# A change to a kernel

A Trainium2 kernel in raw Bass. Each change is traced through the code before it is run; then its result is given, and at the end why.

## The inputs

From the reference program:

~~~python
kernel_name = 'mk_adaln_d1_jaxref_r8_1b26e7'
~~~

The reference program's inputs, by name, type and shape:

~~~text
L0_attn_x: float32 [8, 1024, 128]
L0_attn_ln1_w: float32 [6, 128]
L0_attn_ln1_b: float32 [6, 128]
L0_attn_wq: float32 [6, 128, 128]
L0_attn_wk: float32 [6, 128, 128]
L0_attn_wv: float32 [6, 128, 128]
L0_attn_wo: float32 [6, 128, 128]
L0_attn_bo: float32 [6, 128]
L0_attn_ln2_w: float32 [6, 128]
L0_attn_ln2_b: float32 [6, 128]
L0_attn_w1: float32 [6, 128, 512]
L0_attn_w2: float32 [6, 512, 128]
L0_ffn_w_gate: float32 [352, 128]
L0_ffn_w_up: float32 [352, 128]
L0_ffn_w_down: float32 [128, 352]
L0_c: float32 [8, 128]
L0_wmod: float32 [128, 768]
~~~

## The kernel

This version passes the check below. Parts that the changes do not touch are left out, as marked.

~~~python
from contextlib import ExitStack
import numpy as np
import concourse.bass as bass
from concourse import mybir
F32 = mybir.dt.float32
F16 = mybir.dt.float16
I32 = mybir.dt.int32
ALU = mybir.AluOpType
ACT = mybir.ActivationFunctionType
AX = mybir.AxisListType
P = 128
LN_EPS = 1e-5
# ... lines 13 to 22 left out
def adaln_block(nc, x, ln1_w, ln1_b, wq, wk, wv, wo, bo, ln2_w, ln2_b, w1, w2,
                w_gate, w_up, w_down, cond, wmod, out):
    B, SEQ, D = x.shape
    DEPTH = wq.shape[0]
# ... lines 27 to 29 left out
    HC = HID // P
    T = SEQ // P
    W = T * D
    HALF = W // 2
    TH = T // 2
    PIECES = 2 * HC
    ITEMS = DEPTH * B
# ... lines 37 to 48 left out
    with ctx:
        def sb(name, width, parts=P):
            return ctx.enter_context(nc.sbuf_tensor(name, [parts, width], F32))
        def sem(name):
            return ctx.enter_context(nc.semaphore(name))
# ... lines 54 to 60 stand in the diff
        w1_halves = sb("w1_halves", DEPTH * HID)
        w1_hi = w1_halves[:, 0:DEPTH * HID // 2].bitcast(F16)
        w1_lo = w1_halves[:, DEPTH * HID // 2:DEPTH * HID].bitcast(F16)
        bounds = sb("bounds", 2 * DEPTH)
        row_bounds = sb("row_bounds", P, 2 * DEPTH)
        down_rows = sb("down_rows", 2 * P, 2 * DEPTH)
# ... lines 67 to 79 left out
        norm2_hi, norm2_lo = norm2_halves[:, 0:HALF].bitcast(F16), norm2_halves[:, HALF:W].bitcast(F16)
# ... lines 81 to 88 left out
        bn1, bn2, bn0 = sb("bn1", T * 6), sb("bn2", T * 6), sb("bn0", T * 6)
        mean1, mean2, mean0, row_total, row_gap, row_square = (sb(n, T) for n in ("mean1", "mean2", "mean0", "row_total", "row_gap", "row_square"))
        ve1, ve2, ve0, rstd1, rstd2, rstd0 = (sb(n, T) for n in ("ve1", "ve2", "ve0", "rstd1", "rstd2", "rstd0"))
        nmr2, nmr0 = sb("nmr2", T), sb("nmr0", T)
# ... lines 93 to 96 left out
        f_g, f_x_hat, f_h, f_x_n = (mod_in[:, n * HALF:(n + 1) * HALF] for n in range(4))
# ... lines 98 to 112 left out
        f_turn_bank = [S1[:, n * HALF:n * HALF + IC * P] for n in range(2)]
# ... lines 114 to 117 left out
        def layer_col(kind, layer):
# ... lines 119 to 125 stand in the diff
            sem(n + "_ready") for n in ("wk", "wq", "wv", "wo", "w2"))
        const_steps, identity_ready, mask_ready = (sem(n) for n in ("const_steps", "identity_ready", "mask_ready"))
        cond_exp, cond_steps, cond_silu, cond_turned, cond_ready = (
            sem(n) for n in ("cond_exp", "cond_steps", "cond_silu", "cond_turned", "cond_ready"))
        ln_turned, ln_ready = sem("ln_turned"), sem("ln_ready")
        mod_in_done, mod_in_copied, mod_in_ready = (sem(n) for n in ("mod_in_done", "mod_in_copied", "mod_in_ready"))
        mod_out_done, mod_out_copied, mod_out_steps = (
            sem(n) for n in ("mod_out_done", "mod_out_copied", "mod_out_steps"))
# ... lines 134 to 142 stand in the diff
        t1_done, norm1_t_ready, k_done, q_done = (sem(n) for n in ("t1_done", "norm1_t_ready", "k_done", "q_done"))
        k_max_ready, k_exp_t_ready, k_turned, k_exp_ready, k_rec_ready = (
            sem(n) for n in ("k_max_ready", "k_exp_t_ready", "k_turned", "k_exp_ready", "k_rec_ready"))
        q_max_ready, q_shifted, q_exp_ready, q_sum_ready, q_rec_ready, q_prob_ready, q_turned, q_prob_t_ready = (
            sem(n) for n in ("q_max_ready", "q_shifted", "q_exp_ready", "q_sum_ready", "q_rec_ready",
                             "q_prob_ready", "q_turned", "q_prob_t_ready"))
        z_done, z_n_ready, z_turned, z_t_ready, ctx_done, ctx_t_ready, ctx_o_done, ctx_o_ready = (
            sem(n) for n in ("z_done", "z_n_ready", "z_turned", "z_t_ready", "ctx_done", "ctx_t_ready",
                             "ctx_o_done", "ctx_o_ready"))
        attn_done, x_mid_ready = sem("attn_done"), sem("x_mid_ready")
        bn2_done, mean2_steps, ve2_ready, pow2_done, rstd2_ready, norm2_ready, t2_done, norm2_hi_ready, norm2_t_ready, norm2_lo_ready = (
            sem(n) for n in ("bn2_done", "mean2_steps", "ve2_ready", "pow2_done", "rstd2_ready", "norm2_ready",
                             "t2_done", "norm2_hi_ready", "norm2_t_ready", "norm2_lo_ready"))
        hidden_done, hidden_copied = sem("hidden_done"), sem("hidden_copied")
        hidden_ready = sem("hidden_ready")
        mlp_done = sem("mlp_done")
        f_w_loaded, f_w_padded, f_w_steps, f_w_turned, f_w_ready = (
            sem(n) for n in ("f_w_loaded", "f_w_padded", "f_w_steps", "f_w_turned", "f_w_ready"))
        f_gated, f_x1_ready, f_bn_done, f_mean_steps, f_ve_ready, f_pow_done, f_rstd_ready, f_x_hat_ready, f_h_scaled, f_h_ready = (
# ... lines 162 to 173 left out
        f_down_done, f_scaled, f_out_ready, f_stored = (
            sem(n) for n in ("f_down_done", "f_scaled", "f_out_ready", "f_stored"))
        x_rows = x.rearrange("b (p t) d -> b p (t d)", t=T)
# ... lines 177 to 179 left out
        def _(sp):
            sp.dma_start(cond_s[:, 0:D], cond).then_inc(cond_loaded, 16)
            sp.dma_start(wmod_s, wmod).then_inc(wmod_loaded, 16)
            for n, rows in enumerate((ln1_w, ln1_b, ln2_w, ln2_b)):
                sp.dma_start(ln_rows[n * DEPTH:(n + 1) * DEPTH, :], rows).then_inc(ln_loaded, 16)
            for b in range(2):
                sp.dma_start(x_in[:, b * W:(b + 1) * W], x_rows[b]).then_inc(x_loaded[b], 16)
# ... lines 187 to 194 stand in the diff
                after(sp, q_done, l * B)
                sp.dma_start(wq_s[:, :], wq[bass.ds(l, 1)].rearrange("l f o -> f (l o)")).then_inc(wq_ready, 16)
                after(sp, ctx_done, l * B)
                sp.dma_start(wv_s[:, :], wv[bass.ds(l, 1)].rearrange("l f o -> f (l o)")).then_inc(wv_ready, 16)
                after(sp, ctx_o_done, l * B)
                sp.dma_start(wo_s[:, :], wo[bass.ds(l, 1)].rearrange("l f o -> f (l o)")).then_inc(wo_ready, 16)
# ... lines 201 to 209 stand in the diff
                sp.dma_start(f_w[:, c0:c0 + (IC - 1) * D].rearrange("p (c k) -> p c k", k=D),
# ... lines 211 to 224 stand in the diff
                emit(i, norm=True, first=True, second=True, front=True)
            emit(B - 2, norm=True, first=True, second=True, layer0=True)
            with engine.Fori(B - 1, ITEMS - 1) as i:
                emit(i, norm=True, first=True, second=True)
            emit(ITEMS - 1, norm=True, first=True, second=True, ahead=False)
        def drain(emit, n):
            emit(ITEMS + n, attention=False, norm=n == 0, first=n <= 1, second=True, ahead=False)
        LAG = 5
        def ffn_phases(emit, engine, first):
            for v in range(first, LAG + 1):
                emit(v, range(0, v + 1))
            with engine.Fori(LAG + 1, UNITS) as v:
                emit(v, range(0, LAG + 1))
            for v in range(UNITS, UNITS + LAG):
                emit(v, range(v - UNITS + 1, LAG + 1))
        @block.tensor
        def _(pe):
# ... lines 242 to 256 left out
            def prepare_mod_out(batches):
                for b in batches:
# ... lines 259 to 267 stand in the diff
            def second_mlp(j, tiles):
                for t in tiles:
                    h = t // TH
                    o = mlp[h][:, (t % TH) * D:(t % TH + 1) * D]
                    if t % TH == 0:
# ... lines 273 to 281 left out
            def first_mlp(j, pieces):
                for n in pieces:
# ... lines 284 to 288 left out
                    if n == 0:
                        pe.wait_ge(norm2_t_ready, j + 1)
                    after(pe, hidden_copied, PIECES * j + n - 1)
                    nc.tensor.matmul(ring[n % 2], hi, rows_hi, start=True, stop=False)
                    nc.tensor.matmul(ring[n % 2], lo, rows_hi, start=False, stop=False)
# ... lines 294 to 300 stand in the diff
                    after(pe, q_prob_t_ready, i)
                    for t in range(T):
                        last = nc.tensor.transpose(tile(S0, t), tile(norm1, t), identity[:, :])
                    last.then_inc(t1_done, 1)
                if second:
                    second_mlp(k, range(0, 2))
                if attention:
# ... lines 308 to 310 left out
                    for h in range(2):
                        last = nc.tensor.matmul(S1[:, h * HALF:(h + 1) * HALF], wk_s[:, :],
                                                norm1_t[:, h * HALF:(h + 1) * HALF], start=True, stop=True)
                    last.then_inc(k_done, 1)
                    pe.wait_ge(wq_ready, 16 * (i // B + 1))
# ... lines 316 to 323 stand in the diff
                    pe.wait_ge(k_exp_t_ready, i + 1)
                    for t in range(T):
                        last = nc.tensor.transpose(tile(S1, t), tile(k_exp_t, t), identity[:, :])
                    last.then_inc(k_turned, 1)
                if first:
# ... lines 329 to 335 stand in the diff
                    for t in range(T):
                        last = nc.tensor.matmul(S1[:, 0:D], tile(k_exp, t), tile(norm1, t),
                                                start=(t == 0), stop=(t == T - 1))
                    last.then_inc(z_done, 1)
                if first:
# ... lines 341 to 343 left out
                if attention:
                    pe.wait_ge(z_n_ready, i + 1)
                    nc.tensor.transpose(S1[:, HALF:HALF + D], z_n, identity[:, :]).then_inc(z_turned, 1)
# ... lines 347 to 354 left out
                if first:
                    first_mlp(j, range(3, 4))
                if second:
                    second_mlp(k, range(7, 8))
                if attention:
# ... lines 360 to 367 stand in the diff
                    pe.wait_ge(q_prob_ready, i + 1)
                    for t in range(T):
                        last = nc.tensor.transpose(tile(S0, t), tile(q_prob, t), identity[:, :])
                    last.then_inc(q_turned, 1)
                if first:
                    first_mlp(j, range(6, PIECES))
                if attention:
                    pe.wait_ge(ctx_o_ready, i + 1)
                    pe.wait_ge(q_prob_t_ready, i + 1)
# ... lines 377 to 382 stand in the diff
                        pe.wait_ge(mod_out_copied, B)
                    else:
                        after(pe, hidden_copied, PIECES * m)
                    for t in range(T):
                        last = nc.tensor.transpose(tile(ring_pair, t), tile(norm2, t), identity[:, :])
                    last.then_inc(t2_done, 1)
            phases(emit, pe)
            drain(emit, 0)
            drain(emit, 1)
# ... lines 392 to 413 left out
            def emit_ffn(v, stages):
# ... lines 415 to 451 left out
        def _(act):
# ... lines 453 to 458 left out
            def normalise2(j, tiles):
                for t in tiles:
# ... lines 461 to 463 left out
                    last = act.activation(tile(norm2, t), x_all[:, bass.ds((j % B) * W + t * D, D)], ACT.Identity,
                                          scale=rstd2[:, t:t + 1], bias=nmr2[:, t:t + 1])
                    if t == T - 1:
                        last.then_inc(norm2_ready, 1)
            def copy_hidden(j, pieces):
                for n in pieces:
                    h, c = n // HC, n % HC
                    act.wait_ge(hidden_done, PIECES * j + n + 1)
                    if c == 0:
                        after(act, mlp_done, 2 * (j - 1) + h + 1)
                    act.activation(hidden_t[:, c * W + h * HALF:c * W + (h + 1) * HALF], ring[n % 2],
                                   ACT.Copy).then_inc(hidden_copied, 1)
            def prepare_mod_out(batches):
# ... lines 477 to 488 stand in the diff
                    after(act, q_done, i)
                    act.activation(norm1_t, S0[:, :], ACT.Identity, scale=layer_col(LN1W, i // B),
                                   bias=layer_col(LN1B, i // B)).then_inc(norm1_t_ready, 1)
                if first:
# ... lines 493 to 496 left out
                    act.activation(norm2_hi, ring_pair[:, :], ACT.Identity, scale=layer_col(LN2W, j // B),
                                   bias=layer_col(LN2B, j // B)).then_inc(norm2_hi_ready, 1)
                    act.wait_ge(scales_ready, 1)
                    after(act, norm2_lo_ready, j)
                    act.activation(norm2_t, ring_pair[:, :], ACT.Identity, scale=layer_col(LN2W, j // B),
                                   bias=layer_col(LN2B, j // B)).then_inc(norm2_t_ready, 1)
                if attention:
# ... lines 504 to 506 left out
                    act.activation(k_exp_t, S1[:, :], ACT.Exp, bias=k_neg_max, accum_out=k_sum).then_inc(k_exp_t_ready, 1)
                if norm:
# ... lines 509 to 515 stand in the diff
                    after(act, z_done, i)
                    act.activation(k_exp, S1[:, :], ACT.Copy).then_inc(k_exp_ready, 1)
# ... lines 518 to 520 left out
                if first:
                    copy_hidden(j, range(1, 2))
                if norm:
# ... lines 524 to 532 stand in the diff
                    act.activation(q_prob_t, S0[:, :], ACT.Copy).then_inc(q_prob_t_ready, 1)
                if first:
                    copy_hidden(j, range(6, PIECES))
            phases(emit, act)
            drain(emit, 0)
            def gate_up(u, t):
                act.wait_ge(f_gate_done, TH * u + t + 1)
# ... lines 540 to 542 left out
                act.wait_ge(f_up_done, TH * u + t + 1)
                act.activation(f_up[:, t * INNER:(t + 1) * INNER], f_up_bank[t % 2], ACT.Copy).then_inc(f_up_ready, 1)
            def emit_ffn(v, stages):
# ... lines 546 to 569 left out
                if 3 in stages:
                    act.wait_ge(f_hid_exponent, v - 2)
                    act.activation(f_hid_m, f_hid_m, ACT.Relu, scale=ROUND_MAGIC, bias=minus_magic[:, :]).then_inc(f_hid_magic, 1)
                if 0 in stages:
                    for t in range(TH):
                        if t == 0:
                            act.wait_ge(scales_ready, 1)
                            act.wait_ge(f_rstd_ready, v + 1)
                            after(act, f_h_scaled, v)
# ... lines 579 to 586 stand in the diff
            act.wait_ge(f_w_turned, 3)
# ... lines 588 to 590 left out
            ffn_phases(emit_ffn, act, 1)
        @block.vector
        def _(dve):
            dve.wait_ge(cond_exp, 1)
            nc.vector.tensor_scalar(cond_s[:, 2 * D:3 * D], cond_s[:, D:2 * D], 1.0, None, ALU.add).then_inc(cond_steps, 1)
# ... lines 596 to 606 left out
            def row_stats(src, bn, mean_out, ve, tiles, bn_done, mean_steps, ve_ready, n, sign=1, between=lambda: None):
                count = held(n + 1)
                for t in range(tiles):
                    last = nc.vector.bn_stats(bn[:, 6 * t:6 * t + 6], src(t))
                last.then_inc(bn_done, 1)
                dve.wait_ge(bn_done, count)
                part = bn[:, 0:6 * tiles].rearrange("p (t k) -> p k t", k=6)
                total, gap, square, mean, var = (a[:, 0:tiles] for a in (row_total, row_gap, row_square, mean_out, ve))
                nc.vector.tensor_tensor(total, part[:, 1], part[:, 4], ALU.add).then_inc(mean_steps, 1)
                nc.vector.tensor_tensor(gap, part[:, 1], part[:, 4], ALU.subtract).then_inc(mean_steps, 1)
                nc.vector.scalar_tensor_tensor(out=square, in0=part[:, 2], scalar=D * LN_EPS, in1=part[:, 5],
                                               op0=ALU.add, op1=ALU.add).then_inc(mean_steps, 1)
                between()
                dve.wait_ge(mean_steps, 5 * n + 3)
                nc.vector.tensor_scalar(mean, total, 0.5 * sign, None, ALU.mult).then_inc(mean_steps, 1)
                nc.vector.scalar_tensor_tensor(out=gap, in0=gap, scalar=0.25, in1=gap, op0=ALU.mult, op1=ALU.mult).then_inc(mean_steps, 1)
                dve.wait_ge(mean_steps, 5 * n + 5)
                nc.vector.scalar_tensor_tensor(out=var, in0=square, scalar=1.0 / D, in1=gap,
                                               op0=ALU.mult, op1=ALU.add).then_inc(ve_ready, 1)
            def front_stats(b):
                dve.wait_ge(ln_ready, 1)
# ... lines 628 to 642 stand in the diff
                for t in range(T):
# ... lines 644 to 655 stand in the diff
                row_stats(lambda t: x_all[:, bass.ds((j % B) * W + t * D, D)], bn1, mean1, ve1, T,
                          bn1_done, mean1_steps, ve1_ready, j)
            def normalise1(j):
                dve.wait_ge(rstd1_ready, j + 1)
                after(dve, z_done, j)
                for t in range(T):
# ... lines 662 to 664 left out
            def add_mlp(j, h):
                dve.wait_ge(mlp_done, 2 * j + h + 1)
                xh = x_all[:, bass.ds((j % B) * W + h * HALF, HALF)]
                nc.vector.scalar_tensor_tensor(out=xh, in0=mlp[h][:, :], scalar=ups[:, bass.ds(2 * DEPTH + j // B, 1)], in1=xh,
                                               op0=ALU.mult, op1=ALU.add).then_inc(x_ready, 1)
            def leaky(j, h):
                dve.wait_ge(hidden_copied, PIECES * j + HC * (h + 1))
                part = hidden_t[:, :].rearrange("p (c k) -> p c k", k=W)[:, :, h * HALF:(h + 1) * HALF]
                nc.vector.scalar_tensor_tensor(out=part, in0=part, scalar=LEAKY, in1=part, op0=ALU.mult,
# ... lines 674 to 676 left out
            def prepare_gates():
                dve.wait_ge(mod_out_copied, B)
# ... lines 679 to 685 stand in the diff
                    dve.wait_ge(mod_out_steps, 4 * n + 3)
                    nc.vector.tensor_tensor(size, size, g, ALU.max).then_inc(mod_out_steps, 1)
                    dve.wait_ge(mod_out_steps, 4 * n + 4)
                    nc.vector.scalar_tensor_tensor(out=g, in0=sign, scalar=-1.0, in1=size, op0=ALU.add,
                                                   op1=ALU.mult).then_inc(mod_out_steps, 1)
                    dve.wait_ge(mod_out_steps, 4 * n + 5)
            def prepare_bounds():
                w, b = (ln_cols[:, n * DEPTH:(n + 1) * DEPTH] for n in (LN2W, LN2B))
                sizes = ups[:, 0:2 * DEPTH]
                nc.vector.tensor_scalar(sizes, ln_cols[:, LN2W * DEPTH:(LN2B + 1) * DEPTH], -1.0, None, ALU.mult).then_inc(bound_steps, 1)
                dve.wait_ge(stage_loaded, 16)
                nc.vector.tensor_reduce(bounds[:, DEPTH:2 * DEPTH], stage.rearrange("p (l k) -> p l k", l=DEPTH), AX.X, ALU.max,
                                        apply_absolute_value=True).then_inc(bound_steps, 1)
                dve.wait_ge(bound_steps, 1)
                nc.vector.tensor_tensor(sizes, sizes, ln_cols[:, LN2W * DEPTH:(LN2B + 1) * DEPTH], ALU.max).then_inc(bound_steps, 1)
                dve.wait_ge(bound_steps, 3)
                nc.vector.scalar_tensor_tensor(out=bounds[:, 0:DEPTH], in0=sizes[:, 0:DEPTH], scalar=1.01 * D ** 0.5,
                                               in1=sizes[:, DEPTH:2 * DEPTH], op0=ALU.mult, op1=ALU.add).then_inc(bounds_ready, 1)
            def power_of_two(ap):
                return nc.vector.tensor_scalar(ap.bitcast(I32), ap.bitcast(I32), EXPONENT_BITS, None, ALU.bitwise_and)
            def prepare_downs():
                top = row_bounds[:, 0:1]
                dve.wait_ge(bounds_turned, 1)
                nc.vector.tensor_reduce(top, mlp[0][0:2 * DEPTH, 0:P], AX.X, ALU.max).then_inc(bound_steps, 1)
                dve.wait_ge(bound_steps, 4)
                nc.vector.tensor_scalar(top, top, BOUND_FLOOR, None, ALU.max).then_inc(bound_steps, 1)
                dve.wait_ge(bound_steps, 5)
                nc.vector.tensor_copy(down_rows[:, 0:P], top.to_broadcast((2 * DEPTH, P))).then_inc(bound_steps, 1)
                dve.wait_ge(bound_steps, 6)
                nc.vector.reciprocal(down_rows[:, P:2 * P], down_rows[:, 0:P]).then_inc(bound_steps, 1)
                dve.wait_ge(bound_steps, 7)
                power_of_two(down_rows[:, P:2 * P]).then_inc(downs_ready, 1)
            def prepare_scales():
                dve.wait_ge(downs_done, 1)
                nc.vector.tensor_copy(downs[:, :], mlp[1][:, 0:2 * DEPTH]).then_inc(bound_steps, 1)
                dve.wait_ge(bound_steps, 8)
                nc.vector.reciprocal(ups[:, 0:2 * DEPTH], downs[:, :]).then_inc(bound_steps, 1)
                dve.wait_ge(bound_steps, 9)
                nc.vector.tensor_scalar(ups[:, 0:2 * DEPTH], ups[:, 0:2 * DEPTH], 1.5, None, ALU.mult).then_inc(bound_steps, 1)
                dve.wait_ge(bound_steps, 10)
                power_of_two(ups[:, 0:2 * DEPTH]).then_inc(bound_steps, 1)
                dve.wait_ge(bound_steps, 11)
                nc.vector.scalar_tensor_tensor(out=ups[:, 2 * DEPTH:3 * DEPTH], in0=ups[:, 0:DEPTH],
                                               scalar=1.0 / (ROW_SIZE * WEIGHT_SIZE), in1=ups[:, DEPTH:2 * DEPTH],
                                               op0=ALU.mult, op1=ALU.mult).then_inc(bound_steps, 1)
                for kind in (LN2W, LN2B):
                    col = ln_cols[:, kind * DEPTH:(kind + 1) * DEPTH]
                    nc.vector.scalar_tensor_tensor(out=col, in0=col, scalar=ROW_SIZE, in1=downs[:, 0:DEPTH],
                                                   op0=ALU.mult, op1=ALU.mult).then_inc(bound_steps, 1)
                nc.vector.tensor_scalar(downs[:, DEPTH:2 * DEPTH], downs[:, DEPTH:2 * DEPTH], WEIGHT_SIZE, None,
                                        ALU.mult).then_inc(bound_steps, 1)
                dve.wait_ge(bound_steps, 15)
                nc.vector.tensor_copy(row_bounds[:, 0:1], row_bounds[:, 0:1]).then_inc(scales_ready, 1)
            def prepare_w1():
                dve.wait_ge(scales_ready, 1)
                for l in range(DEPTH):
                    dve.wait_ge(w1_hi_ready, l + 1)
# ... lines 743 to 749 stand in the diff
                    after(dve, k_exp_t_ready, i)
# ... lines 751 to 755 left out
                    nc.vector.tensor_tensor(heads(q_shift), heads(S0[:, :]),
                                            q_max[:, :].unsqueeze(2).to_broadcast((P, GROUPS, DH)),
                                            ALU.subtract).then_inc(q_shifted, 1)
# ... lines 759 to 762 left out
                if attention:
# ... lines 764 to 766 left out
                    nc.vector.tensor_reduce(q_sum[:, :], heads(q_exp), AX.X, ALU.add).then_inc(q_sum_ready, 1)
                    dve.wait_ge(q_sum_ready, i + 1)
                    after(dve, q_prob_ready, i)
# ... lines 770 to 776 stand in the diff
                    dve.wait_ge(k_rec_ready, i + 1)
                    after(dve, z_turned, i)
                    nc.vector.tensor_scalar(z_n, S1[:, 0:D], k_rec, None, ALU.mult).then_inc(z_n_ready, 1)
                if attention:
                    dve.wait_ge(z_turned, i + 1)
                    after(dve, ctx_done, i)
                    nc.vector.tensor_scalar(z_t, S1[:, HALF:HALF + D], layer_col(LN1W, i // B), layer_col(LN1B, i // B),
                                            ALU.mult, ALU.add).then_inc(z_t_ready, 1)
                if attention:
                    dve.wait_ge(ctx_done, i + 1)
                    after(dve, ctx_o_done, i)
                    nc.vector.tensor_tensor(ctx_t, S1[:, 0:D], head_mask[:, :], ALU.mult).then_inc(ctx_t_ready, 1)
                if first:
                    leaky(j, 0)
                if attention:
                    dve.wait_ge(ctx_o_done, i + 1)
# ... lines 793 to 812 stand in the diff
                    nc.vector.tensor_tensor(xi, S1[:, :], xi, ALU.add).then_inc(x_mid_ready, 1)
                    dve.wait_ge(ln_ready, 1)
                    dve.wait_ge(x_mid_ready, i + 1)
# ... lines 816 to 825 stand in the diff
            front_stats(1)
            normalise1(0)
            front_apply(1)
            phases(emit, dve)
            drain(emit, 0)
# ... lines 831 to 871 left out
            def emit_ffn(v, stages):
# ... lines 873 to 885 left out
                if 0 in stages:
# ... lines 887 to 889 left out
                    row_stats(lambda t: x_all[:, bass.ds(v * HALF + t * D, D)], bn0, mean0, ve0, TH,
                              f_bn_done, f_mean_steps, f_ve_ready, v, sign=-1, between=lift_x)
# ... lines 892 to 956 left out
                    block_ties(f_h_inv).then_inc(f_h_scales, 1)
# ... lines 958 to 968 stand in the diff
            pool.memset(head_mask[:, :], 1.0).then_inc(const_steps, 1)
# ... lines 970 to 980 left out
            def root(rstd, ve, tiles, ve_count, rstd_ready):
# ... lines 982 to 1005 stand in the diff
                    pool.wait_ge(q_rec_ready, i + 1)
                    after(pool, q_turned, i)
                    pool.tensor_tensor(q_prob.rearrange("p (g d) -> p g d", d=DH), q_exp.rearrange("p (g d) -> p g d", d=DH),
# ... lines 1009 to 1020 stand in the diff
                pool.memset(f_w[REST:P, c:c + D], 0.0).then_inc(f_w_padded, 1)
            def blocks(ap):
                return ap.rearrange("p (g k) -> p g k", k=FP4_BLOCK)
            def spread(ap, n):
                return ap.unsqueeze(2).to_broadcast((P, n, FP4_BLOCK))
            def tiles(ap):
                return ap.rearrange("p (t d) -> p t d", d=D)
            def rows(u, n):
                return mod_out[:, bass.ds((u // 2) * 4 * D + n * D, D)].unsqueeze(1).to_broadcast((P, TH, D))
            def gate(u):
# ... lines 1031 to 1038 stand in the diff
                if 1 in stages:
                    u = v - 1
                    pool.wait_ge(f_x_scales, 4 * u + 4)
                    pool.tensor_tensor(blocks(f_x_n), blocks(f_h), spread(f_x_inv[:, :], TH * XB), ALU.mult).then_inc(f_x_n_ready, 1)
                if 3 in stages:
                    u = v - 3
                    pool.wait_ge(f_h_scales, 4 * u + 4)
                    after(pool, f_hid_round, u)
                    pool.tensor_tensor(blocks(f_hid_n), blocks(f_hid), spread(f_h_inv[:, :], TH * IB), ALU.mult).then_inc(f_hid_n_ready, 1)
                if 0 in stages:
                    pool.wait_ge(f_ve_ready, v + 1)
                    after(pool, f_x_hat_ready, v)
                    root(rstd0, ve0, TH, v + 1, f_pow_done)
                    pool.wait_ge(f_pow_done, v + 1)
                    pool.tensor_tensor(nmr0[:, 0:TH], mean0[:, 0:TH], rstd0[:, 0:TH], ALU.mult).then_inc(f_rstd_ready, 1)
                if 1 in stages:
                    u = v - 1
                    pool.wait_ge(f_x_round, u + 1)
                    pool.tensor_tensor(blocks(f_x_q), blocks(f_x_q), spread(f_x_scale[:, :], TH * XB), ALU.mult).then_inc(f_x_q_ready, 1)
                if 4 in stages:
                    u = v - 4
                    pool.wait_ge(f_hid_round, u + 1)
                    pool.wait_ge(f_scale_kept, u + 1)
                    pool.tensor_tensor(blocks(f_hid_q), blocks(f_hid_q), spread(f_h_scale[:, :], TH * IB), ALU.mult).then_inc(f_hid_q_ready, 1)
                if 0 in stages:
                    pool.wait_ge(f_x_hat_ready, v + 1)
                    pool.tensor_tensor(tiles(f_h), tiles(f_x_hat), rows(v, 2), ALU.mult).then_inc(f_h_scaled, 1)
                if 5 in stages:
                    u = v - 5
                    pool.wait_ge(f_scaled, u + 1)
# ... lines 1069 to 1077 stand in the diff
def kernel(**inputs):
    import concourse.bacc as bacc
# ... lines 1080 to 1091 left out
~~~

## The check

Each version is built for the chip and then run in the instruction-level simulator with its race detector on. The run must end, and the outputs must be finite and agree with the reference within bounds. A version can fail by a data race, a semaphore race, a deadlock, NaN or inf, wrong values, a read of memory that it has not written, or a refusal by the build. The simulator fills memory that was never written with NaN and refuses most reads of bytes that still belong to an earlier tile.

## Change 1, to the kernel above

~~~diff
--- before.py
+++ after.py
@@ -54,7 +54,7 @@
         def after(eng, semaphore, value):
             if not (isinstance(value, int) and value <= 0):
                 eng.wait_ge(semaphore, value)
-        x_in = sb("x_in", B * W)
+        x_in = sb("x_in", 2 * W)
         x_all = sb("x_all", B * W)
         mod_in = sb("mod_in", B * 2 * D)
         mod_out = sb("mod_out", B * 4 * D)
@@ -119,7 +119,7 @@
             return ln_cols[:, bass.ds(kind * DEPTH + layer, 1)]
         LN1W, LN1B, LN2W, LN2B = range(4)
         x_loaded = [sem(f"x_loaded{b}") for b in range(2)]
-        x_rest_loaded = sem("x_rest_loaded")
+        x_rest_loaded, x_back_loaded = sem("x_rest_loaded"), sem("x_back_loaded")
         cond_loaded, wmod_loaded, ln_loaded, bo_loaded, stage_loaded = (
             sem(n) for n in ("cond_loaded", "wmod_loaded", "ln_loaded", "bo_loaded", "stage_loaded"))
         wk_ready, wq_ready, wv_ready, wo_ready, w2_ready = (
@@ -134,9 +134,9 @@
         bound_steps, bounds_ready, bounds_turned, downs_ready, downs_done, scales_ready, w1_hi_ready, w1_ready = (
             sem(n) for n in ("bound_steps", "bounds_ready", "bounds_turned", "downs_ready", "downs_done", "scales_ready",
                              "w1_hi_ready", "w1_ready"))
-        bn0_done, mean0_steps, ve0_ready, rstd0_ready, centred0 = (
-            sem(n) for n in ("bn0_done", "mean0_steps", "ve0_ready", "rstd0_ready", "centred0"))
-        front_ready = sem("front_ready")
+        bn0_done, mean0_steps, ve0_ready, pow0_done, rstd0_ready, centred0 = (
+            sem(n) for n in ("bn0_done", "mean0_steps", "ve0_ready", "pow0_done", "rstd0_ready", "centred0"))
+        front_hat_ready, front_scaled, front_ready = (sem(n) for n in ("front_hat_ready", "front_scaled", "front_ready"))
         x_ready = sem("x_ready")
         bn1_done, mean1_steps, ve1_ready, rstd1_ready, norm1_ready = (
             sem(n) for n in ("bn1_done", "mean1_steps", "ve1_ready", "rstd1_ready", "norm1_ready"))
@@ -187,8 +187,6 @@
             sp.dma_start(stage.rearrange("p (l k) -> p l k", l=DEPTH), w1.rearrange("l f h -> f l h")).then_inc(stage_loaded, 16)
             bo_src = bo.rearrange("l o -> (l o)").rearrange("(a k) -> a k", a=1)
             sp.dma_start(bo_rows[:, :], bo_src.to_broadcast((P, DEPTH * D))).then_inc(bo_loaded, 16)
-            for b in range(2, B):
-                sp.dma_start(x_in[:, b * W:(b + 1) * W], x_rows[b]).then_inc(x_rest_loaded, 16)
             def load_layer(l):
                 after(sp, k_done, l * B)
                 sp.dma_start(wk_s[:, :], wk[bass.ds(l, 1)].rearrange("l f o -> f (l o)")).then_inc(wk_ready, 16)
@@ -201,9 +199,21 @@
                 after(sp, mlp_done, l * B * 2)
                 sp.dma_start(w2_s[:, :].rearrange("p (c o) -> p c o", c=HC),
                              w2[bass.ds(l, 1)].rearrange("l (c p) o -> p (l c) o", p=P)).then_inc(w2_ready, 16)
+            def load_x(b):
+                return sp.dma_start(x_in[:, bass.ds((b % 2) * W, W)], x_rows[bass.ds(b, 1)].rearrange("b p k -> p (b k)"))
             load_layer(0)
+            sp.wait_ge(front_ready, 1)
+            load_x(2).then_inc(x_rest_loaded, 16)
+            for b in range(3, B):
+                sp.wait_ge(x_rest_loaded, 16 * (b - 2))
+                sp.wait_ge(front_ready, b - 1)
+                load_x(b).then_inc(x_rest_loaded, 16)
             with sp.Fori(1, DEPTH) as l:
                 load_layer(l)
+            sp.wait_ge(front_ready, B)
+            load_x(0).then_inc(x_back_loaded, 16)
+            sp.wait_ge(x_back_loaded, 16)
+            load_x(1).then_inc(x_back_loaded, 16)
             sp.wait_ge(attn_done, ITEMS)
             for n, wt in enumerate((w_gate, w_up)):
                 c0 = n * IC * D
@@ -211,14 +221,22 @@
                              wt[0:(IC - 1) * P, :].rearrange("(c p) k -> p c k", p=P)).then_inc(f_w_loaded, 16)
                 sp.dma_start(f_w[0:REST, c0 + (IC - 1) * D:c0 + IC * D], wt[(IC - 1) * P:INNER, :]).then_inc(f_w_loaded, 16)
             sp.dma_start(f_w[:, 2 * IC * D:WCOLS], w_down).then_inc(f_w_loaded, 16)
-            with sp.Fori(0, B) as b:
+            def store(b):
                 sp.wait_ge(f_out_ready, 2 * b + 2)
                 sp.dma_start(out_rows[bass.ds(b, 1)].rearrange("b p k -> p (b k)"),
                              x_all[:, bass.ds(b * W, W)]).then_inc(f_stored, 16)
+            for b in range(2, B):
+                sp.wait_ge(x_back_loaded, 16 * b)
+                sp.wait_ge(f_x1_ready, 2 * (b - 1))
+                load_x(b).then_inc(x_back_loaded, 16)
+                if b >= 4:
+                    store(b - 4)
+            for b in range(B - 4, B):
+                store(b)
             sp.wait_ge(f_stored, 16 * B)
         def phases(emit, engine):
-            emit(0, front=True, prepare=True)
-            emit(1, norm=True, front=True)
+            emit(0, front=True, prepare=1)
+            emit(1, norm=True, front=True, prepare=2)
             emit(2, norm=True, first=True, front=True)
             emit(3, norm=True, first=True, second=True, front=True)
             with engine.Fori(4, B - 2) as i:
@@ -259,9 +277,10 @@
                     after(pe, mod_out_copied, b - 1)
                     nc.tensor.matmul(ring[b % 2], tile(cond_b, b), wmod_s[:, 2 * D:6 * D],
                                      start=True, stop=True).then_inc(mod_out_done, 1)
-            def prepare_scales():
+            def prepare_bounds():
                 pe.wait_ge(bounds_ready, 1)
                 nc.tensor.transpose(mlp[0][0:2 * DEPTH, 0:P], bounds[:, :], identity[:, :]).then_inc(bounds_turned, 1)
+            def prepare_downs():
                 pe.wait_ge(downs_ready, 1)
                 nc.tensor.matmul(mlp[1][:, 0:2 * DEPTH], down_rows[:, P:2 * P], identity[0:2 * DEPTH, 0:2 * DEPTH],
                                  start=True, stop=True).then_inc(downs_done, 1)
@@ -294,7 +313,7 @@
                     pe.wait_ge(w1_ready, DEPTH)
                     pe.wait_ge(norm2_lo_ready, j + 1)
                     nc.tensor.matmul(ring[n % 2], hi, rows_lo, start=False, stop=True).then_inc(hidden_done, 1)
-            def emit(i, attention=True, norm=False, first=False, second=False, ahead=True, front=False, layer0=False, prepare=False):
+            def emit(i, attention=True, norm=False, first=False, second=False, ahead=True, front=False, layer0=False, prepare=0):
                 m, j, k = i - 1, i - 2, i - 3
                 if attention:
                     pe.wait_ge(norm1_ready, i + 1)
@@ -316,8 +335,10 @@
                     for t in range(T):
                         last = nc.tensor.matmul(tile(S0, t), tile(norm1_t, t), wq_s[:, :], start=True, stop=True)
                     last.then_inc(q_done, 1)
-                if prepare:
+                if prepare == 1:
                     prepare_mod_out(range(0, B // 2))
+                if prepare == 2:
+                    prepare_downs()
                 if second:
                     second_mlp(k, range(2, 4))
                 if attention:
@@ -329,7 +350,7 @@
                     first_mlp(j, range(0, 1))
                 if second:
                     second_mlp(k, range(4, 5))
-                if prepare:
+                if prepare == 1:
                     prepare_mod_out(range(B // 2, B))
                 if attention:
                     pe.wait_ge(k_exp_ready, i + 1)
@@ -360,8 +381,6 @@
                     pe.wait_ge(ctx_t_ready, i + 1)
                     pe.wait_ge(wo_ready, 16 * (i // B + 1))
                     nc.tensor.matmul(S1[:, HALF:HALF + D], ctx_t, wo_s[:, :], start=True, stop=True).then_inc(ctx_o_done, 1)
-                if prepare:
-                    prepare_scales()
                 if first:
                     first_mlp(j, range(4, 6))
                 if attention:
@@ -377,6 +396,8 @@
                     for t in range(T):
                         last = nc.tensor.matmul(tile(S1, t), tile(q_prob_t, t), ctx_o, start=True, stop=True)
                     last.then_inc(attn_done, 1)
+                if prepare == 1:
+                    prepare_bounds()
                 if norm:
                     pe.wait_ge(norm2_ready, m + 1)
                     if isinstance(m, int) and m == 0:
@@ -477,12 +498,20 @@
                 for b in batches:
                     act.wait_ge(mod_out_done, b + 1)
                     act.activation(mod_out[:, b * 4 * D:(b + 1) * 4 * D], ring[b % 2], ACT.Copy).then_inc(mod_out_copied, 1)
+            def front_hat(b):
+                for t in range(T):
+                    if t == 0:
+                        act.wait_ge(ln_ready, 1)
+                        act.wait_ge(rstd0_ready, b + 1)
+                    last = act.activation(x_all[:, bass.ds(b * W + t * D, D)], x_in[:, bass.ds((b % 2) * W + t * D, D)], ACT.Identity,
+                                          scale=rstd0[:, t:t + 1], bias=nmr0[:, t:t + 1])
+                last.then_inc(front_hat_ready, 1)
             def prepare_w1():
                 act.wait_ge(scales_ready, 1)
                 for l in range(DEPTH):
                     act.activation(w1_hi[:, l * HID:(l + 1) * HID], stage[:, l * HID:(l + 1) * HID], ACT.Copy,
                                    scale=downs[:, DEPTH + l:DEPTH + l + 1]).then_inc(w1_hi_ready, 1)
-            def emit(i, attention=True, norm=False, first=False, second=False, ahead=True, front=False, layer0=False, prepare=False):
+            def emit(i, attention=True, norm=False, first=False, second=False, ahead=True, front=False, layer0=False, prepare=0):
                 m, j = i - 1, i - 2
                 if attention:
                     act.wait_ge(t1_done, i + 1)
@@ -509,7 +538,7 @@
                     normalise2(m, range(0, 4))
                 if first:
                     copy_hidden(j, range(0, 1))
-                if prepare:
+                if prepare == 1:
                     prepare_mod_out(range(0, B // 2))
                 if attention:
                     act.wait_ge(k_turned, i + 1)
@@ -524,9 +553,12 @@
                     normalise2(m, range(4, T))
                 if first:
                     copy_hidden(j, range(2, 6))
-                if prepare:
+                if prepare == 1:
                     prepare_mod_out(range(B // 2, B))
+                if prepare == 2:
                     prepare_w1()
+                if front:
+                    front_hat(i + 2)
                 if attention:
                     act.wait_ge(q_turned, i + 1)
                     after(act, attn_done, i)
@@ -579,8 +611,8 @@
                         last = act.activation(f_x_hat[:, t * D:(t + 1) * D], x_all[:, bass.ds(v * HALF + t * D, D)], ACT.Identity,
                                               scale=rstd0[:, t:t + 1], bias=nmr0[:, t:t + 1])
                     last.then_inc(f_x_hat_ready, 1)
+            drain(emit, 1)
             emit_ffn(0, range(0, 1))
-            drain(emit, 1)
             for n in range(2):
                 act.wait_ge(f_w_turned, n + 1)
                 act.activation(f_wt[:, n * INNER:(n + 1) * INNER], S0[:, n * HALF:n * HALF + INNER], ACT.Copy).then_inc(f_w_ready, 1)
@@ -628,15 +660,16 @@
                 if isinstance(b, int) and b < 2:
                     dve.wait_ge(x_loaded[b], 16)
                 else:
-                    dve.wait_ge(x_rest_loaded, 16 * (B - 2))
+                    dve.wait_ge(x_rest_loaded, 16 * (b - 1))
                 after(dve, rstd0_ready, b)
-                row_stats(lambda t: x_in[:, bass.ds(b * W + t * D, D)], bn0, mean0, ve0, T, bn0_done, mean0_steps, ve0_ready, b)
+                row_stats(lambda t: x_in[:, bass.ds((b % 2) * W + t * D, D)], bn0, mean0, ve0, T, bn0_done, mean0_steps, ve0_ready, b,
+                          sign=-1)
             def front_apply(b):
                 for t in range(T):
                     last = nc.vector.scalar_tensor_tensor(
                         out=x_all[:, bass.ds(b * W + t * D, D)], in0=x_in[:, bass.ds(b * W + t * D, D)],
                         scalar=mean0[:, t:t + 1], in1=mod_in[:, bass.ds(b * 2 * D + D, D)],
-                        op0=ALU.subtract, op1=ALU.mult)
+                        op0=ALU.add, op1=ALU.mult)
                 last.then_inc(centred0, 1)
                 dve.wait_ge(centred0, b + 1)
                 dve.wait_ge(rstd0_ready, b + 1)
@@ -644,12 +677,11 @@
                     last = nc.vector.scalar_tensor_tensor(
                         out=x_all[:, bass.ds(b * W + t * D, D)], in0=x_all[:, bass.ds(b * W + t * D, D)],
                         scalar=rstd0[:, t:t + 1], in1=mod_in[:, bass.ds(b * 2 * D, D)], op0=ALU.mult, op1=ALU.add)
-                    if t % TH == TH - 1:
-                        last.then_inc(front_ready, 1)
+                last.then_inc(front_ready, 1)
             def stats1(j, layer0):
                 dve.wait_ge(ln_ready, 1)
                 if layer0:
-                    dve.wait_ge(front_ready, 2 * (j + 1))
+                    dve.wait_ge(front_ready, j + 1)
                 else:
                     dve.wait_ge(x_ready, 2 * (j - B + 1))
                 after(dve, rstd1_ready, j)
@@ -679,7 +711,7 @@
                 mo = mod_out[:, :].rearrange("p (b k) -> p b k", b=B)
                 nc.vector.tensor_scalar(mo[:, :, 2 * D:3 * D], mo[:, :, 2 * D:3 * D], 1.0, None, ALU.add).then_inc(mod_out_steps, 1)
                 for n, g in enumerate((mo[:, :, 0:D], mo[:, :, 3 * D:4 * D])):
-                    size = norm2.rearrange("p (b k) -> p b k", b=B)
+                    size = norm2_t.rearrange("p (b k) -> p b k", b=B)
                     sign = norm2_halves.rearrange("p (b k) -> p b k", b=B)
                     nc.vector.tensor_scalar(size, g, -1.0, GATE_FLOOR, ALU.mult, ALU.max).then_inc(mod_out_steps, 1)
                     nc.vector.tensor_scalar(sign, g, 0.0, 2.0, ALU.is_ge, ALU.mult).then_inc(mod_out_steps, 1)
@@ -743,7 +775,7 @@
                     nc.vector.scalar_tensor_tensor(out=w1_lo[:, l * HID:(l + 1) * HID], in0=stage[:, l * HID:(l + 1) * HID],
                                                    scalar=downs[:, DEPTH + l:DEPTH + l + 1], in1=w1_hi[:, l * HID:(l + 1) * HID],
                                                    op0=ALU.mult, op1=ALU.subtract).then_inc(w1_ready, 1)
-            def emit(i, attention=True, norm=False, first=False, second=False, ahead=True, front=False, layer0=False, prepare=False):
+            def emit(i, attention=True, norm=False, first=False, second=False, ahead=True, front=False, layer0=False, prepare=0):
                 j, k = i - 2, i - 3
                 if attention:
                     dve.wait_ge(k_done, i + 1)
@@ -770,7 +802,7 @@
                     nc.vector.reciprocal(q_rec[:, :], q_sum[:, :]).then_inc(q_rec_ready, 1)
                 if front:
                     front_stats(i + 2)
-                if prepare:
+                if prepare == 1:
                     prepare_bounds()
                 if attention:
                     dve.wait_ge(z_done, i + 1)
@@ -793,20 +825,16 @@
                     after(dve, attn_done, i)
                     nc.vector.scalar_tensor_tensor(out=ctx_o, in0=bo_rows[:, bass.ds((i // B) * D, D)], scalar=1.0 / HEADS,
                                                    in1=S1[:, HALF:HALF + D], op0=ALU.mult, op1=ALU.add).then_inc(ctx_o_ready, 1)
-                if prepare:
-                    prepare_downs()
+                if prepare == 2:
+                    prepare_scales()
+                    prepare_w1()
                     prepare_gates()
-                    prepare_scales()
                 if second:
                     add_mlp(k, 1)
                 if ahead:
                     normalise1(i + 1)
-                if front:
-                    front_apply(i + 2)
                 if first:
                     leaky(j, 1)
-                if prepare:
-                    prepare_w1()
                 if attention:
                     dve.wait_ge(attn_done, i + 1)
                     xi = x_all[:, bass.ds((i % B) * W, W)]
@@ -816,10 +844,12 @@
                     after(dve, rstd2_ready, i)
                     row_stats(lambda t: x_all[:, bass.ds((i % B) * W + t * D, D)], bn2, mean2, ve2, T,
                               bn2_done, mean2_steps, ve2_ready, i, sign=-1)
+                if prepare == 1:
+                    prepare_downs()
+            front_stats(0)
             dve.wait_ge(mod_in_copied, 2)
             ca = mod_in[:, :].rearrange("p (b k) -> p b k", b=B)[:, :, D:2 * D]
             nc.vector.tensor_scalar(ca, ca, 1.0, None, ALU.add).then_inc(mod_in_ready, 1)
-            front_stats(0)
             dve.wait_ge(mod_in_ready, 1)
             front_apply(0)
             stats1(0, True)
@@ -958,11 +988,10 @@
                 if 0 in stages:
                     dve.wait_ge(f_x_scales, 4 * v + 3)
                     block_ties(f_x_inv).then_inc(f_x_scales, 1)
+            drain(emit, 1)
             emit_ffn(0, range(0, 1))
-            drain(emit, 1)
-            emit_ffn(1, range(0, 2))
             drain(emit, 2)
-            ffn_phases(emit_ffn, dve, 2)
+            ffn_phases(emit_ffn, dve, 1)
         @block.gpsimd
         def _(pool):
             pool.memset(identity[:, :], 0.0).then_inc(const_steps, 1)
@@ -982,24 +1011,35 @@
                 return pool.tensor_tensor(rstd[:, 0:tiles], ve[:, 0:tiles], minus_half[:, 0:tiles], ALU.pow).then_inc(rstd_ready, 1)
             def front_root(b):
                 pool.wait_ge(ve0_ready, b + 1)
-                after(pool, front_ready, 2 * b)
-                root(rstd0, ve0, T, b + 1, rstd0_ready)
+                after(pool, front_ready, b)
+                root(rstd0, ve0, T, b + 1, pow0_done)
+                pool.wait_ge(pow0_done, b + 1)
+                pool.tensor_tensor(nmr0[:, :], mean0[:, :], rstd0[:, :], ALU.mult).then_inc(rstd0_ready, 1)
+            def front_rows(b):
+                xb = x_all[:, bass.ds(b * W, W)].rearrange("p (t d) -> p t d", d=D)
+                sa, ca = (mod_in[:, bass.ds(b * 2 * D + n * D, D)].unsqueeze(1).to_broadcast((P, T, D)) for n in range(2))
+                pool.wait_ge(mod_in_ready, 1)
+                pool.wait_ge(front_hat_ready, b - 1)
+                pool.tensor_tensor(xb, xb, ca, ALU.mult).then_inc(front_scaled, 1)
+                pool.wait_ge(mod_in_ready, 1)
+                pool.wait_ge(front_scaled, b - 1)
+                pool.tensor_tensor(xb, xb, sa, ALU.add).then_inc(front_ready, 1)
             def root1(j):
                 pool.wait_ge(ve1_ready, j + 1)
                 after(pool, norm1_ready, j)
                 root(rstd1, ve1, T, j + 1, rstd1_ready)
-            def emit(i, attention=True, norm=False, first=False, second=False, ahead=True, front=False, layer0=False, prepare=False):
+            def emit(i, attention=True, norm=False, first=False, second=False, ahead=True, front=False, layer0=False, prepare=0):
                 m, j = i - 1, i - 2
+                if first:
+                    pool.wait_ge(norm2_t_ready, j + 1)
+                    after(pool, hidden_done, PIECES * j)
+                    pool.tensor_tensor(norm2_lo, norm2_t, norm2_hi, ALU.subtract).then_inc(norm2_lo_ready, 1)
                 if norm:
                     pool.wait_ge(ve2_ready, m + 1)
                     after(pool, norm2_ready, m)
                     root(rstd2, ve2, T, m + 1, pow2_done)
                     pool.wait_ge(pow2_done, m + 1)
                     pool.tensor_tensor(nmr2[:, :], mean2[:, :], rstd2[:, :], ALU.mult).then_inc(rstd2_ready, 1)
-                if first:
-                    pool.wait_ge(norm2_t_ready, j + 1)
-                    after(pool, hidden_done, PIECES * j)
-                    pool.tensor_tensor(norm2_lo, norm2_t, norm2_hi, ALU.subtract).then_inc(norm2_lo_ready, 1)
                 if ahead:
                     root1(i + 1)
                 if attention:
@@ -1009,12 +1049,13 @@
                                        q_rec[:, :].unsqueeze(2).to_broadcast((P, GROUPS, DH)), ALU.mult).then_inc(q_prob_ready, 1)
                 if front:
                     front_root(i + 2)
+                    front_rows(i + 2)
             front_root(0)
             root1(0)
             front_root(1)
             phases(emit, pool)
             drain(emit, 0)
-            pool.wait_ge(norm2_lo_ready, ITEMS - 1)
+            pool.wait_ge(rstd2_ready, ITEMS)
             pool.wait_ge(attn_done, ITEMS)
             for n in range(2):
                 c = (n * IC + IC - 1) * D
@@ -1031,8 +1072,9 @@
                 pool.wait_ge(x_ready, 2 * (ITEMS - B) + u + 1)
                 xu = x_all[:, bass.ds(u * HALF, HALF)]
                 pool.tensor_tensor(tiles(f_g), tiles(xu), rows(u, 0), ALU.mult).then_inc(f_gated, 1)
+                pool.wait_ge(x_back_loaded, 16 * (u // 2 + 1))
                 pool.wait_ge(f_gated, u + 1)
-                pool.tensor_tensor(xu, f_g, x_in[:, bass.ds(u * HALF, HALF)], ALU.add).then_inc(f_x1_ready, 1)
+                pool.tensor_tensor(xu, f_g, x_in[:, bass.ds((u % 4) * HALF, HALF)], ALU.add).then_inc(f_x1_ready, 1)
             def emit_ffn(v, stages):
                 if 0 in stages:
                     gate(v)
@@ -1069,9 +1111,8 @@
                     xo = x_all[:, bass.ds(u * HALF, HALF)]
                     pool.tensor_tensor(xo, xo, f_out, ALU.add).then_inc(f_out_ready, 1)
             pool.wait_ge(f_w_padded, 2)
-            emit_ffn(0, range(0, 1))
             drain(emit, 1)
-            ffn_phases(emit_ffn, pool, 1)
+            ffn_phases(emit_ffn, pool, 0)
 _INS = ["L0_attn_x", "L0_attn_ln1_w", "L0_attn_ln1_b", "L0_attn_wq", "L0_attn_wk", "L0_attn_wv", "L0_attn_wo",
         "L0_attn_bo", "L0_attn_ln2_w", "L0_attn_ln2_b", "L0_attn_w1", "L0_attn_w2", "L0_ffn_w_gate", "L0_ffn_w_up",
         "L0_ffn_w_down", "L0_c", "L0_wmod"]
~~~

### Trace

1. Hunks in order.
- `x_in` shrinks from `B * W` to `2 * W`.
- New semaphores: `x_back_loaded`, `pow0_done`, `front_hat_ready`, `front_scaled`.
- SP loads batches 2 to B-1 into slot `b % 2`, reloads 0 and 1 after the layer loads, reloads 2 to B-1 in the tail, and stores are unrolled.
- `prepare` becomes 0/1/2. PE: `prepare_bounds` at the end of emit(0), `prepare_downs` in emit(1).
- ACT: `front_hat(i + 2)`; `prepare_w1` moves to emit(1); drain 1 precedes `emit_ffn(0)`.
- DVE: stats use the slot and a negative mean; `front_ready` is +1 per batch; gates use `norm2_t`; scales, w1 and gates are in emit(1); `front_stats(0)` is earlier; the tail is reordered.
- Pool: `front_root` also makes `nmr0`; `front_rows` is new; norm2_lo precedes root2; the final wait changes; `gate` reads `(u % 4) * HALF`; drain 1 comes first.

2. Front slots. Could `load_x(2)` overwrite batch 0? It waits `front_ready` 1, carried by the last second-pass op of `front_apply(0)`, which followed `wait_ge(centred0, 1)`, so the reads of `x_in` are over. `load_x(3)` waits 2, after `front_apply(1)`. `load_x(4)` waits 3, which is `front_rows(2)`; that waited `front_hat_ready` 1, so ACT has read slot 0, and ACT waited on `rstd0_ready` 3, hence on the statistics. The last, `load_x(B-1)`, waits B-2, meaning batch B-3 is done. Slots hold.

3. DMA counts. `x_rest_loaded`: b=3 waits 16 before issuing, b=4 waits 32, so one load is in flight. DVE waits `16 * (b - 1)`: 16 for b=2, 32 for b=3. The Trainium skill's DMA page warns that two DMAs in flight sharing a semaphore can satisfy a count early; the waits of SP rule that out here. `x_back_loaded` runs likewise: 16 before load 1, then `16 * b` before load b.

4. Does `front_ready`, now raised by DVE and Pool, mix increments? DVE gives 1 and 2. Pool's first is in `front_rows(2)`, after `front_root(2)` waited `front_ready` 2. The two sources are ordered.

5. Arithmetic. `sign=-1` makes `mean0` negative. `front_apply` uses `ALU.add`, giving x - mean, then times (1+scale), times rstd, plus shift. `front_hat` gives `x*rstd0 + mean0*rstd0`. In `front_rows`, n=1 is `ca` at `b*2D + D` and n=0 is `sa`, matching `front_apply`; `front_scaled >= b - 1` orders the in-place add, and `mod_in_ready` covers `ca`. Values agree.

6. Small buffers. Is `rstd0` or `nmr0` overwritten while ACT reads? `front_root(3)` waits `front_ready` 3, after front_hat(2). `front_root(1)` waits 1 and `front_root(2)` waits 2, covering DVE's scalar reads. `mean0`: `front_stats(b)` waits `rstd0_ready` b, which is now raised by the multiply that reads `mean0`. DVE's own reads of `mean0` in `front_apply(1)` ended with the `centred0` wait.

7. Waiting cycle in the front? Emit(1): DVE `front_stats(3)` needs load 3, which needs `front_ready` 2, and `rstd0_ready` 3 from Pool emit(0). Pool emit(0) ends in `front_rows(2)`, needing ACT `front_hat(2)` in emit(0), which needs `front_root(2)`, issued just before. ACT places it ahead of `q_turned`, on which `q_prob` and `front_root` do not depend. At i=4, load 6 needs `front_ready` 5, from Pool emit(2). Every dependency points backwards.

8. Prepare chain. `bounds_ready` comes from DVE in emit(0); PE transposes after attn(0); DVE's `prepare_downs` ends emit(0); PE's downs matmul in emit(1) waits `downs_ready`, an earlier DVE block; `prepare_scales` follows `ctx_o(1)`. ACT blocks on `scales_ready` in emit(1) after `k_exp(1)`. Does DVE need a later ACT op before scales? The matmuls behind `z_done`, `ctx_done` and `ctx_o_done` read only `k_exp`, DVE products and the loaded `wv_s` and `wo_s`. ACT's w1 copies then release DVE's `w1_hi_ready` waits. `bound_steps` still runs 1–3, 4–7, 8–15. The `mlp` banks are first used by second_mlp at i=3, behind `leaky` on DVE, after both reads.

9. Gate scratch. ACT writes `norm2` in emit(1), which is why `size` is now `norm2_t`. But `prepare_gates` now follows `scales_ready`, so can ACT's emit(2) write `norm2_hi` or `norm2_t` under it? ACT emit(2) first waits `t1_done` 3; PE's transpose waits `norm1_ready` 3; `normalise1(2)` is issued by DVE after gates, whose loop ends with `wait_ge(mod_out_steps, 9)` for n=1 (1, then 2–5, 6–9). That closes it. The width is W, as for `norm2`, since ACT fills `norm2_t` from `ring_pair`. Where `stage` lives is left out; it is read by w1 before the gates write scratch.

10. LN2 columns: `prepare_scales` rescales them in emit(1); ACT passed `scales_ready` in its `prepare_w1` there, before norm2_hi of item 0 in emit(2).

11. Pool reorder. norm2_lo waits `norm2_t_ready` j+1, which ACT issues ahead of `normalise2` in the same emit, so it does not need rstd2(m). The final wait, `rstd2_ready` ITEMS, is on the last Pool product of drain 0. What `f_w` overlays is left out.

12. Reload. `load_x(0)` and `load_x(1)` wait `front_ready` B, so both slots are free. Load b waits `f_x1_ready` 2(b-1), i.e. units up to 2b-3, exactly batch b-2. Pool waits `16 * (u // 2 + 1)`; `(u % 4) * HALF` gives u=4 slot 0 and u=7 the second half of slot 1. Can `store(b-4)` starve loading? It needs units through 2b-7, finished in emission v=2b-2, whose gate needs batch b-1, already loaded. Stores 0 to B-5, then B-4 to B-1: B in total, each once.

13. Tail order. DVE drain 1 runs before `emit_ffn(0)`, as do ACT's and Pool's. DVE stage 0 needs Pool's gate(0) and ACT's x_hat, both behind their own drain 1. ACT's copies there need `mlp_done` of item ITEMS-2, which PE forms from hidden made in drain 0. Pool's gate(0) needs only `x_ready` of the last layer's first batch. `drain(emit, 2)` on DVE afterwards needs PE's last second_mlp, independent of `emit_ffn`. No cycle in the printed lines.

14. FFN reuse of `mod_in`, `rstd0` and `mean0`: Pool waited `front_hat_ready` B-2, which covers ACT's last read of `rstd0`, DVE passed `front_ready` B in `stats1(B-1)`, and Pool's gate(0) waits for DVE's later `x_ready`; ACT writes `f_x_hat` only after Pool's `f_rstd_ready`.

15. Weighing: no fault is found. The riskiest new access is the `norm2_t`/`norm2_halves` scratch in emit(1), closed by `pe.wait_ge(norm1_ready, i + 1)` behind the `mod_out_steps` wait. Residual risk lies in the left-out overlays of `stage` and `f_w`. The forecast is a pass.

Verdict before the run: it passes the check (chance of passing: 82 in 100).

### Result

The version passed the check.

## Why change 1 passed

A near version failed with a data race:

~~~text
RaceCondition: Serialization hazard (Pool instruction with Q7 core 6 writing SBUF partitions 96-111 then Pool instruction with Q7 core 0 writing SBUF partitions 96-111): the earlier instruction is Pool instruction #279 and engine Pool is only synchronized with Pool instructions through #278 when the current instruction issues; two Q7 cores both reading, or both writing, the same 16 SBUF partitions at the same time can corrupt data and hang the Pool engine (seen on trn2 hardware). Make the Pool engine wait for the earlier instruction's completion before it issues the current one.
Earlier instruction:
[cut]
~~~

From that version to this one:

~~~diff
--- before.py
+++ after.py
@@ -1056,5 +1056,5 @@
             phases(emit, pool)
             drain(emit, 0)
-            pool.wait_ge(norm2_lo_ready, ITEMS - 1)
+            pool.wait_ge(rstd2_ready, ITEMS)
             pool.wait_ge(attn_done, ITEMS)
             for n in range(2):
~~~

The easiest place to break is Pool's move from `drain(emit, 0)` to `pool.memset(f_w[REST:P, c:c + D], 0.0)`. Change 1 puts `norm2_lo` before the root of item m in Pool's `emit`, so the last Pool instruction of drain 0 is now the `nmr2` product, which raises `rstd2_ready` to ITEMS. `pool.wait_ge(rstd2_ready, ITEMS)` waits for exactly that product.

The near version kept `pool.wait_ge(norm2_lo_ready, ITEMS - 1)`, which covers only the earlier subtraction. The wait on `pow2_done` covers the power and leaves the product open. This fits the message: synchronized through #278, with #279 open. The pair is not named in the printed part; likely #279 is the `nmr2` product and the later instruction the first memset.

The rule comes from the message: two Q7 cores must not both write the same 16 partitions at once. Cores count from the operand's start partition. From start 0, core 6 has partitions 96-111; the memset starts at `REST`, likely 96, so core 0 has them. Different buffers do not help. The Trainium skill's page "GPSIMD Engine Reference" says consecutive Pool instructions are not a barrier between cores. Before change 1, the subtraction came last and the old wait covered it. On the way back, `pool.wait_ge(f_w_padded, 2)` covers both memsets.

The trace in hindsight. The forecast was right, but the deciding place was passed over. Step 11 saw that `rstd2_ready` ITEMS is on the last Pool product, yet never asked which Q7 cores the `REST` start selects; step 15 then named the gate scratch as the riskiest access.

Step 13 is false in "Pool's gate(0) needs only `x_ready`": for u=0 it also waits `x_back_loaded` 16 and its own `f_gated` 1. Load 0 is issued after the last layer's weight loads and `front_ready` B, and neither waits on the FFN tail, so no cycle follows.

The counts in steps 3, 8, 9 and 12 hold when recounted. Steps 9, 11 and 15 left the overlays of `stage` and `f_w` open; the pass settles them for the simulator only, and a chip was not run.

To carry over. When Pool instructions are reordered before one whose operand starts at another partition, check that Pool waits for the instruction that is now last, even if the buffers differ, because the Q7 cores are counted from each operand's start.
